# A change to a kernel

A Trainium2 kernel in raw Bass. Each change is traced through the code before it is run; then its result is given, and at the end why.

## The inputs

From the reference program:

~~~python
kernel_name = 'mk_seq_postln_d1_jaxref_r8_73ab13'
~~~

The reference program's inputs, by name, type and shape:

~~~text
L0_attn_x: float32 [2, 1024, 256]
L0_attn_qkv: float32 [256, 768]
L0_attn_o_proj: float32 [256, 256]
L0_attn_gamma: float32 [256]
L0_attn_beta: float32 [256]
L0_ffn_wq: float32 [256, 2048]
L0_ffn_bq: float32 [2048]
L0_ffn_wk: float32 [256, 2048]
L0_ffn_bk: float32 [2048]
L0_ffn_wv: float32 [256, 2048]
L0_ffn_bv: float32 [2048]
L0_ffn_wo: float32 [2048, 256]
L0_ffn_bo: float32 [256]
L0_ffn_ln1_w: float32 [256]
L0_ffn_ln1_b: float32 [256]
L0_ffn_ln2_w: float32 [256]
L0_ffn_ln2_b: float32 [256]
L0_ffn_w_gate: float32 [256, 4]
L0_ffn_we1: float32 [4, 256, 256]
L0_ffn_be1: float32 [4, 256]
L0_ffn_we2: float32 [4, 256, 256]
L0_ffn_be2: float32 [4, 256]
~~~

## The kernel

This version passes the check below. Parts that the changes do not touch are left out, as marked.

~~~python
from contextlib import ExitStack
import numpy as np
import concourse.bass as bass
from concourse import mybir
F32 = mybir.dt.float32
F32R = mybir.dt.float32r
BF16 = mybir.dt.bfloat16
ALU = mybir.AluOpType
ACT = mybir.ActivationFunctionType
AX = mybir.AxisListType
P = 128
BATCH, T, D = 2, 1024, 256
NT = T // P
KD = D // P
HEADS, HD = 16, 128
PAIRS = HEADS // 2
EXPERTS, INNER = 4, 256
EPS = 1e-5
CH = 512
NC = T // CH
TC = CH // P
# ... lines 22 to 24 left out
ROOT_SCALE = float(HD ** -0.25)
# ... lines 26 to 43 left out
VALUES = values_of(LAST) + 1
QK_JC = ((0, 0), (1, 0), (0, 1), (1, 1))
TG = [[i + 1] if i < 4 else [4, i - 3] for i in range(NT)]
LN_VECTORS = (0, 0, 1, 1, 2, 2)
# ... lines 48 to 53 stand in the diff
        self.sem, self.step, self.signalled = sem, step, 0
        self.place = {key: n for n, key in enumerate(order)}
    def at(self, *key):
        return (self.place[key] + 1) * self.step
    def up(self, *key):
        assert self.place[key] == self.signalled, key
        self.signalled += 1
        return self.step
class Steps:
    def __init__(self, sem):
        self.sem, self.n = sem, 0
# ... lines 65 to 67 left out
def build(nc, A):
    with ExitStack() as ctx:
        def sb(name, shape, dt=F32):
            return ctx.enter_context(nc.sbuf_tensor(name, shape, dt))
        def sem(name):
            return ctx.enter_context(nc.semaphore(name))
        def event(name, order, step=1):
            return Event(sem(name), list(order), step)
        spill = nc.dram_tensor("x1_rows", (BATCH, T, D), F32).ap()
        ps_s = ctx.enter_context(nc.psum_tensor("ps_s", [P, 4, CH], F32))
        ps_t = ctx.enter_context(nc.psum_tensor("ps_t", [P, 2, CH], F32))
        ps_m = ctx.enter_context(nc.psum_tensor("ps_m", [P, 2, CH], F32))
        ident = sb("ident", [P, P])
        causal = sb("causal", [P, T], BF16)
        minus_half = sb("minus_half", [P, 2 * TC])
        zero = sb("zero", [P, 1])
        held = sb("held", [P, 1])
        rope = sb("rope", [P, 2, T])
        cos_t, sin_t = rope[:, 0, :], rope[:, 1, :]
        x1_back = rope[:, :, :].rearrange("p a (t d) -> p (a t) d", d=D)
# ... lines 88 to 92 left out
        w_gate = sb("w_gate", [P, KD, EXPERTS])
# ... lines 94 to 102 left out
        acc = sb("acc", [P, BATCH, NT, D])
# ... lines 104 to 111 left out
        prob_s = sb("prob_s", [P, 10 * P])
        prob_b = sb("prob_b", [P, 2, T])
        out_st = prob_b[:, :, :].rearrange("p a (t d) -> p (a t) d", d=D)
# ... lines 115 to 117 left out
        be2 = work[:, 4:6, :].rearrange("p a (e n) -> p (a e) n", n=D)
# ... lines 119 to 135 left out
        var = sb("var", [P, NC, 2, TC])
        recip = sb("recip", [P, NC, TC])
        rstd = sb("rstd", [P, NC, 2, TC])
# ... lines 139 to 153 left out
        comb = sb("comb", [P, BATCH, NT, EXPERTS])
# ... lines 155 to 181 left out
        be2_ld = sem("be2_ld")
# ... lines 183 to 196 left out
        tail_rows_done = sem("tail_rows_done")
        rows_end = event("rows_end", [(*key, t) for key in jobs if key[0] >= END_JOB for t in range(TC)])
# ... lines 199 to 207 left out
        x1_added = event("x1_added", chunks)
# ... lines 209 to 247 left out
        rinv_done = event("rinv_done", [(u, c) for u in range(UNITS) for c in range(NC)])
# ... lines 249 to 258 left out
        gated = event("gated", [(b,) for b in range(BATCH)])
        mid_mm = event("mid_mm", mids)
        gelu_done = event("gelu_done", mids)
        mid_hi_done = event("mid_hi_done", mids)
# ... lines 263 to 270 stand in the diff
        def rows_event(job):
            return rows_dve if job in (0, 1, 4) else rows_act
        def hT_event(job):
# ... lines 274 to 280 left out
        def score_range(i):
            if i < 4:
                return slice(i * CH, i * CH + (i + 1) * P)
            width = (i + 1) * P // 2
            middle = i % 2 * 2 * CH + CH
            return slice(middle - width, middle + width)
        all_scores = ps_s[:, :, :].rearrange("p a n -> p (a n)")
        def probs(i):
            if i < 4:
                first = (0, 1, 3, 6)[i] * P
                return prob_s[:, first:first + (i + 1) * P]
            return prob_b[:, i % 2, 0:(i + 1) * P]
        def transposed(i, j):
            first = 4 * j + (4 if i < 4 else 0)
            return slice(first, first + TG[i][j]), slice(i % 4 * P, (i % 4 + 1) * P)
        def t_bank(u, i, j):
            return ps_t[:, t_mm.place[u, i, j] % 2, :]
        def vec_bank(m):
# ... lines 299 to 304 stand in the diff
            return whole[:, e * CH:(e + 1) * CH]
        def we1_part(n, e, k):
            return flat((qk_hi, qk_lo)[n][:, 0])[:, (2 * e + k) * INNER:(2 * e + k + 1) * INNER]
# ... lines 308 to 326 left out
        def _(pe):
# ... lines 328 to 347 left out
            def product(out, lhs, rhs, first, last):
                for k, (x, y) in enumerate(((0, 0), (0, 1), (1, 0))):
                    ins = pe.matmul(out, lhs[x], rhs[y], start=first and k == 0, stop=last and k == 2)
                return ins
# ... lines 352 to 367 left out
            def fold_product(m):
# ... lines 369 to 373 left out
                for i in range(KD):
                    for d in range(KD):
                        part = slice(d * D + i * P, d * D + (i + 1) * P)
# ... lines 377 to 401 left out
            def project_q(u, x):
# ... lines 403 to 405 left out
                if u < 2:
# ... lines 407 to 410 left out
                    for k in range(KD):
                        if x % 2 == 0 and not u:
                            pe.wait_ge(hT_lo_dve.sem, hT_lo_dve.at(0, c, k))
                        part = slice(j * P, (j + 1) * P)
# ... lines 415 to 467 left out
            def transposes(u, i):
# ... lines 469 to 471 left out
                for j, size in enumerate(TG[i]):
# ... lines 473 to 475 left out
                    for k in range(size):
                        part = slice((4 * j + k) * P, (4 * j + k + 1) * P)
# ... lines 478 to 491 left out
            def outputs(u, c):
# ... lines 493 to 496 left out
                tiles = TC * (c + 1)
# ... lines 498 to 506 left out
            def out_project(u, c, g):
# ... lines 508 to 513 left out
                for t in range(2):
                    tile = slice((2 * g + t) * P, (2 * g + t + 1) * P)
                    last = product(out[:, t * D:(t + 1) * D], (oT_hi[:, tile], oT_lo[:, tile]),
                                   (wo_hi[:, h, :], wo_lo[:, h, :]), True, True)
                last.then_inc(wo_mm.sem, wo_mm.up(u, c, g))
            def bias_row():
                out = take_bank("bob")
                pe.wait_ge(bv_lo_done, 1)
                pe.matmul(out[:, 0:D], ones[:, :], bv_hi[:, :], start=True, stop=False)
                pe.matmul(out[:, 0:D], ones[:, :], bv_lo[:, :], start=False, stop=True).then_inc(bob_mm, 1)
            def gate_logits(b, c):
# ... lines 525 to 528 left out
                for t in range(TC):
                    for k in range(KD):
                        last = pe.matmul(out[:, t * EXPERTS:(t + 1) * EXPERTS], hf[:, k, t * P:(t + 1) * P],
                                         w_gate[:, k, :], start=(k == 0), stop=(k == KD - 1))
                last.then_inc(gate_mm.sem, gate_mm.up(b, c))
            def expert_in(b, u):
                c, e = u // EXPERTS, u % EXPERTS
# ... lines 536 to 539 left out
                for i in range(2):
                    out = take_bank("mid", b, 2 * u + i)
                    part = slice(i * P, (i + 1) * P)
                    for k in range(KD):
                        last = product(out, (we1_part(0, e, k)[:, part], we1_part(1, e, k)[:, part]),
                                       hT(b, k, slice(c * CH, (c + 1) * CH)), k == 0, k == KD - 1)
                    last.then_inc(mid_mm.sem, mid_mm.up(b, 2 * u + i))
            def expert_out(b, u):
                e = u % EXPERTS
                if b == 0 and u < EXPERTS:
                    pe.wait_ge(we_lo.sem, we_lo.at(2, e))
                pe.wait_ge(mid_lo_done.sem, mid_lo_done.at(b, 2 * u + 1))
                for g in range(2):
                    n = 2 * u + g
                    if 16 * b + n >= 4:
                        pe.wait_ge(mixed.sem, 16 * b + n - 3)
                    elif n == 0:
                        pe.wait_ge(exp_done.sem, exp_done.at(LAST, NT - 1))
                    for t in range(2):
                        tile = slice((2 * g + t) * P, (2 * g + t + 1) * P)
                        for i in range(2):
# ... lines 561 to 566 stand in the diff
                fold_weight(1)
                vectors(0)
                warm(0)
                warm(1)
# ... lines 571 to 832 left out
        def _(act):
            def load_weights(m):
                cols = slice(2 * D, 3 * D) if m else slice(0, 2 * D)
                act.dma_start(qkv_st[:, :, cols],
                              A["L0_attn_qkv"].rearrange("(k p) n -> p k n", p=P)[:, :, cols]).then_inc(w_attn_ld[m], 16)
            def load_norm(row, name):
                act.dma_start(norm_st[row:row + 2, :], A[name].rearrange("(r n) -> r n", n=P)).then_inc(norm_ld, 16)
            def double(b, c):
                act.wait_ge(rows_dve.sem, rows_dve.at(b, c, TC - 1))
                x = flat(acc[:, b, tiles_of(c), :])
                act.activation(x, x, ACT.Copy, scale=2.0).then_inc(doubled.sem, doubled.up(b, c))
            def load_proj():
                act.dma_start(op_st, A["L0_attn_o_proj"].rearrange("(k p) n -> p k n", p=P)).then_inc(op_ld, 16)
# ... lines 846 to 851 left out
            def high_fold(m):
                act.wait_ge(fold_mm.sem, fold_mm.at(m))
                dst = (pT_hi[:, 0, :], pT_hi[:, 1, :], pT_hi[:, 2, :], flat(wo_hi[:, :, :]), flat(wv_hi[:, :, :]))[m]
                act.activation(dst, m_bank("fold", m), ACT.Identity,
                               scale=S1_SCALE if m == 0 else 1.0).then_inc(fold_hi.sem, fold_hi.up(m))
            def ln_affine(job, c):
# ... lines 858 to 860 left out
                for k in range(KD):
# ... lines 862 to 869 left out
                    src = m_bank("ln", job, c, k) if job else ps_s[:, KD * c + k, :]
                    act.activation(hf[:, k, :], src, ACT.Identity, bias=ln_b[:, m, k:k + 1],
                                   scale=ln_w[:, m, k:k + 1]).then_inc(ln_f.sem, ln_f.up(job, c, k))
                    if job:
                        act.activation(hT_hi[:, b, k, c * CH:(c + 1) * CH], src, ACT.Identity, bias=ln_b[:, m, k:k + 1],
                                       scale=ln_w[:, m, k:k + 1]).then_inc(hT_hi_act.sem, hT_hi_act.up(job, c, k))
            def ln_rows(job, c):
# ... lines 877 to 881 left out
                for t in range(TC):
                    if job in (2, 3):
                        act.wait_ge(ln_x1.sem, ln_x1.at(job, c, t))
                        ins = act.activation(rows[:, t, :], acc[:, b, TC * c + t, :], ACT.Identity, bias=zero[:, 0:1],
                                             scale=rstd[:, c, 1, t:t + 1])
                    else:
# ... lines 888 to 893 stand in the diff
                    act.wait_ge(stored[c].sem, stored[c].at(0))
                for t in range(TC):
                    ins = act.activation(out_st[:, TC * c + t, :], acc[:, b, TC * c + t, :], ACT.Identity,
                                         bias=nmr[:, c, t:t + 1], scale=rstd[:, c, 0, t:t + 1])
                    ins.then_inc(rows_end.sem, rows_end.up(END_JOB + b, c, t))
# ... lines 899 to 903 left out
            def add_bias(u, x):
# ... lines 905 to 912 left out
                act.activation(qb[:, x % 2, :], m_bank("q", u, x), ACT.Identity,
                               bias=bqk[:, j, head_:head_ + 1]).then_inc(qb_done.sem, qb_done.up(u, x))
# ... lines 915 to 919 left out
            def high_values(s, g):
                act.wait_ge(v_mm.sem, v_mm.at(s, g))
                act.activation(flat(v_hi[:, s % 2, 2 * g:2 * g + 2, :]), m_bank("v", s, g),
                               ACT.Copy).then_inc(v_hi_done.sem, v_hi_done.up(s, g))
            def high_qk_weights(p, h):
# ... lines 925 to 927 left out
                act.activation(wqk_hi[:, h].rearrange("p j k n -> p (j k n)"), wst[:, 0, :], ACT.Copy,
                               scale=ROOT_SCALE).then_inc(wqk_hi_done.sem, wqk_hi_done.up(p, h))
            def high_v_weights(p):
                act.wait_ge(wv_ld.sem, wv_ld.at(p))
                act.wait_ge(v_mm.sem, v_mm.at(2 * p + 1, 3))
                act.activation(flat(wv_hi[:, :, :]), wst[:, 1, :],
# ... lines 934 to 971 left out
            def gelu_mid(b, n):
# ... lines 973 to 977 left out
                act.activation(gelu[:, n % 2, :], m_bank("mid", b, n), ACT.Gelu,
                               bias=be1[:, n // 2 % EXPERTS, n % 2:n % 2 + 1]).then_inc(gelu_done.sem, gelu_done.up(b, n))
            def high_mid(b, n):
                u = n // 2
                act.wait_ge(gelu_done.sem, gelu_done.at(b, n))
                if 8 * b + u >= 2:
                    act.wait_ge(out_mm.sem, 16 * b + 2 * (u - 1))
# ... lines 985 to 1171 left out
            def ends():
# ... lines 1173 to 1263 left out
                gate_exps(1, 1)
                middle(0, 7)
                middle(1, 0)
# ... lines 1267 to 1272 stand in the diff
                middle(1, 6)
                end_rows(0, 1)
                middle(1, 7)
# ... lines 1276 to 1281 left out
        def _(dve):
            def link(ins, links):
                ins.then_inc(links.sem, 1)
                dve.wait_ge(links.sem, links.next())
            def low_fold(m):
                dve.wait_ge(fold_hi.sem, fold_hi.at(m))
                hi = (pT_hi[:, 0, :], pT_hi[:, 1, :], pT_hi[:, 2, :], flat(wo_hi[:, :, :]), flat(wv_hi[:, :, :]))[m]
                lo = (pT_lo[:, 0, :], pT_lo[:, 1, :], pT_lo[:, 2, :], flat(wo_lo[:, :, :]), flat(wv_lo[:, :, :]))[m]
                dve.scalar_tensor_tensor(lo, m_bank("fold", m), S1_SCALE if m == 0 else 1.0, hi.bitcast(F32), ALU.mult,
                                         ALU.subtract).then_inc(fold_lo.sem, fold_lo.up(m))
            def copy_vectors(m):
# ... lines 1293 to 1297 left out
                else:
                    dve.tensor_scalar(flat(bqk[:, :, :]), src[:, n - 2 * HEADS:n], ROOT_SCALE, None, ALU.mult)
                    dve.tensor_copy(vec[:, NORM_ROWS:VEC_ROWS], src[:, 0:n]).then_inc(vec_done, 1)
            def ln_stats(job, c):
                b = job % 2
                for t in range(TC):
                    if t % 2 == 0:
# ... lines 1305 to 1308 left out
                        elif job < END_JOB:
                            dve.wait_ge(bob_added.sem, bob_added.at(b, c))
                        else:
                            dve.wait_ge(mixed.sem, mixed.at(b, 8 * c + 6 + t // 2))
                    last = dve.bn_stats(stats[:, c, t, :], acc[:, b, TC * c + t, :])
                link(last, ln_links)
                dve.tensor_copy(held[:, 0:1], zero[:, 0:1])
# ... lines 1316 to 1318 left out
                last = dve.tensor_scalar(var[:, c, 0, :], mv[:, c, :, 1], EPS, None, ALU.add)
                if job in (2, 3):
                    link(last, ln_links)
                    link(dve.reciprocal(recip[:, c, :], var[:, c, 0, :]), ln_links)
                    link(dve.tensor_tensor(recip[:, c, :], recip[:, c, :], mv[:, c, :, 1], ALU.mult), ln_links)
# ... lines 1324 to 1331 stand in the diff
                dve.tensor_copy(held[:, 0:1], zero[:, 0:1])
# ... lines 1333 to 1344 stand in the diff
            def ln_apply(job, c):
                b = job % 2
                dve.wait_ge(ln_rstd.sem, ln_rstd.at(job, c))
                if job in (2, 3):
                    for t in range(TC):
                        rows_ = acc[:, b, TC * c + t, :]
                        dve.tensor_scalar(rows_, rows_, mv[:, c, t, 0:1], rstd[:, c, 0, t:t + 1], ALU.subtract,
                                          ALU.mult).then_inc(ln_x1.sem, ln_x1.up(job, c, t))
                elif job >= 5:
                    dve.scalar_tensor_tensor(nmr[:, c, :], mv[:, c, :, 0], -1.0, rstd[:, c, 0, :], ALU.mult,
                                             ALU.mult).then_inc(ln_nmr.sem, ln_nmr.up(job, c))
                else:
# ... lines 1357 to 1359 left out
                    for t in range(TC):
                        dve.tensor_scalar(rows[:, t, :], acc[:, b, TC * c + t, :], mv[:, c, t, 0:1], rstd[:, c, 0, t:t + 1],
                                          ALU.subtract, ALU.mult).then_inc(rows_dve.sem, rows_dve.up(job, c, t))
            def split_first(c):
                cols = slice(c * CH, (c + 1) * CH)
# ... lines 1365 to 1370 left out
            def low_first(u, x):
                j, c = QK_JC[x]
                cols = slice(c * CH, (c + 1) * CH)
# ... lines 1374 to 1376 left out
            def rotate(u, x):
# ... lines 1378 to 1385 left out
                dve.scalar_tensor_tensor(qc[:, ring3(u, x), :], m_bank("q", u, x), bqk[:, j, head_:head_ + 1],
                                         cos_t[:, c * CH:(c + 1) * CH], ALU.add,
                                         ALU.mult).then_inc(cos_done.sem, cos_done.up(u, x))
            def low_values(s, g):
                dve.wait_ge(v_hi_done.sem, v_hi_done.at(s, g))
                part = (slice(None), s % 2, slice(2 * g, 2 * g + 2), slice(None))
# ... lines 1392 to 1399 left out
            def add_value_bias(p, h):
                dve.wait_ge(wo_ld.sem, wo_ld.at(p, h))
                scale = bv[:, 2 * p + h:2 * p + h + 1]
                if (p, h) == (0, 0):
                    dve.wait_ge(vec_done, 2)
                    ins = dve.tensor_scalar(bv_sum[:, :], wo_st[:, :], scale, None, ALU.mult)
                else:
                    n = bv_added.place[p, h]
                    dve.wait_ge(bv_added.sem, n)
                    ins = dve.scalar_tensor_tensor(bv_sum[:, :], wo_st[:, :], scale, bv_sum[:, :], ALU.mult, ALU.add)
                ins.then_inc(bv_added.sem, bv_added.up(p, h))
            def add_bias_row():
                dve.wait_ge(bob_mm, 1)
                dve.wait_ge(bo_ld, 16)
                dve.tensor_tensor(bob[:, 0, :], m_bank("bob")[:, 0:D], bo[:, :], ALU.add).then_inc(bob_done, 1)
# ... lines 1415 to 1430 left out
            def invert(u, c):
                dve.wait_ge(exp_done.sem, exp_done.at(u, TC * c + TC - 1))
                dve.reciprocal(rinv[:, u % 2, tiles_of(c)], rsum[:, u % 2, tiles_of(c)]).then_inc(
                    rinv_done.sem, rinv_done.up(u, c))
            def accumulate(u, c, g):
# ... lines 1436 to 1451 left out
                for t in range(2):
                    tile = TC * c + 2 * g + t
                    last = dve.scalar_tensor_tensor(acc[:, b, tile, :], src[:, t * D:(t + 1) * D],
                                                    rinv[:, u % 2, tile:tile + 1], acc[:, b, tile, :], ALU.mult, ALU.add)
                last.then_inc(acc_done.sem, acc_done.up(u, c, g))
            def gate_copy(b, c):
                dve.wait_ge(gate_mm.sem, gate_mm.at(b, c))
                dve.tensor_copy(logit[:, tiles_of(c), :], m_bank("gate", b, c)[:, 0:TC * EXPERTS].rearrange(
                    "p (t e) -> p t e", e=EXPERTS)).then_inc(gate_got.sem, gate_got.up(b, c))
            def gating_1(b):
                wide = [P, NT, EXPERTS]
# ... lines 1463 to 1466 left out
            def gating_2(b):
                wide = [P, NT, EXPERTS]
                dve.wait_ge(gate_exp.sem, gate_exp.at(b, 0))
                link(dve.tensor_reduce(g2[:, :, :], prob4[:, :, :], AX.X, ALU.add), gate_links)
                link(dve.reciprocal(g3[:, :, :], g2[:, :, :]), gate_links)
                link(dve.tensor_tensor(prob4[:, :, :], prob4[:, :, :], g3[:, :, :].to_broadcast(wide), ALU.mult), gate_links)
                for a in range(EXPERTS):
                    if a:
                        last = dve.tensor_tensor(beats[:, :, 0:a, a], prob4[:, :, a:a + 1].to_broadcast([P, NT, a]),
                                                 prob4[:, :, 0:a], ALU.is_gt)
                    if a + 1 < EXPERTS:
                        last = dve.tensor_tensor(beats[:, :, a + 1:, a],
                                                 prob4[:, :, a:a + 1].to_broadcast([P, NT, EXPERTS - 1 - a]),
                                                 prob4[:, :, a + 1:], ALU.is_ge)
                link(last, gate_links)
                link(dve.tensor_reduce(rank[:, :, :], beats[:, :, :, :], AX.X, ALU.add), gate_links)
                dve.tensor_scalar(is1[:, :, :], rank[:, :, :], 0.0, None, ALU.is_equal)
                link(dve.tensor_scalar(is2[:, :, :], rank[:, :, :], 1.0, None, ALU.is_equal), gate_links)
                link(dve.tensor_tensor(rank[:, :, :], prob4[:, :, :], is2[:, :, :], ALU.mult), gate_links)
                dve.tensor_reduce(g4[:, :, :], rank[:, :, :], AX.X, ALU.add)
# ... lines 1487 to 1489 left out
            def gating_3(b):
                wide = [P, NT, EXPERTS]
                dve.wait_ge(gate_exp.sem, gate_exp.at(b, 1))
                link(dve.tensor_scalar(g2[:, :, :], e21[:, :, :], 1.0, None, ALU.add), gate_links)
                link(dve.reciprocal(g3[:, :, :], g2[:, :, :]), gate_links)
                dve.tensor_tensor(is1[:, :, :], is1[:, :, :], g3[:, :, :].to_broadcast(wide), ALU.mult)
# ... lines 1496 to 1516 stand in the diff
                    link(dve.tensor_tensor(halves, halves, be2[:, e:e + 1, :].to_broadcast([P, 2, D]), ALU.add), mix_links)
# ... lines 1518 to 1523 stand in the diff
                    tile = TC * c + 2 * g + t
                    last = dve.scalar_tensor_tensor(acc[:, b, tile, :], bank[:, t * D:(t + 1) * D],
                                                    comb[:, b, tile, e:e + 1], acc[:, b, tile, :], ALU.mult, ALU.add)
                last.then_inc(mixed.sem, mixed.up(b, n))
# ... lines 1528 to 1699 left out
            def ends():
# ... lines 1701 to 1795 left out
                mix(0, 1, 0)
                mix(0, 1, 1)
                gate_copy(1, 0)
                ln_apply(5, 1)
                mix(0, 2, 0)
                gate_copy(1, 1)
                mix(0, 2, 1)
                gating_1(1)
                mix(0, 3, 0)
                mix(0, 3, 1)
                gating_2(1)
                mix(0, 4, 0)
                mix(0, 4, 1)
                ln_stats(6, 0)
                mix(0, 5, 0)
                mix(0, 5, 1)
                mix(0, 6, 0)
                mix(0, 6, 1)
                gating_3(1)
                mix(0, 7, 0)
                ln_apply(6, 0)
                mix(0, 7, 1)
                mix(1, 0, 0)
                mix(1, 0, 1)
                ln_stats(6, 1)
                mix(1, 1, 0)
                mix(1, 1, 1)
                mix(1, 2, 0)
                mix(1, 2, 1)
                ln_apply(6, 1)
                mix(1, 3, 0)
                mix(1, 3, 1)
                mix(1, 4, 0)
                mix(1, 4, 1)
                ln_stats(7, 0)
                ln_apply(7, 0)
                mix(1, 5, 0)
# ... lines 1833 to 1845 stand in the diff
            ends()
        @block.gpsimd
        def _(pool):
            pool.memset(ident[:, :], 0.0)
            pool.memset(zero[:, :], 0.0)
            pool.memset(prob_s[:, 0:P], 0.0)
            pool.memset(causal[:, :], 0.0)
            pool.memset(minus_half[:, :], -0.5).then_inc(const_done, 1)
# ... lines 1854 to 1856 left out
            pool.affine_select(out=prob_s[:, 0:P], in_=prob_s[:, 0:P], compare_op=ALU.is_ge, fill=MASKED,
                               base=0, pattern=[[-1, P]], channel_multiplier=1).then_inc(const_done, 1)
            pool.wait_ge(const_done, 2)
            pool.tensor_copy(causal[:, T - P:T], prob_s[:, 0:P])
            pool.memset(ones[:, :].bitcast(F32), 1.0)
            pool.memset(beats[:, :, :, :], 0.0).then_inc(const_done, 1)
            def ln_power(job, c):
                pool.wait_ge(ln_var.sem, ln_var.at(job, c))
                if 1 <= job <= END_JOB:
                    ready = rows_event(job - 1)
                    pool.wait_ge(ready.sem, ready.at(job - 1, c, TC - 1))
                elif job > END_JOB:
                    pool.wait_ge(rows_end.sem, rows_end.at(job - 1, c, TC - 1))
                n = 2 if job in (2, 3) else 1
                pool.tensor_tensor(flat(rstd[:, c, 0:n, :]), flat(var[:, c, 0:n, :]), minus_half[:, 0:n * TC],
                                   ALU.pow).then_inc(ln_rstd.sem, ln_rstd.up(job, c))
            def tail_power(g):
# ... lines 1874 to 1881 stand in the diff
                for k in range(KD):
                    pool.wait_ge(hT_hi_act.sem, hT_hi_act.at(job, c, k))
                    pool.tensor_tensor(hT_lo[:, b, k, cols], hf[:, k, :], hT_hi[:, b, k, cols].bitcast(F32),
                                       ALU.subtract).then_inc(hT_lo_pool.sem, hT_lo_pool.up(job, c, k))
            def low_v_weights(p):
                pool.wait_ge(wv_hi_done.sem, wv_hi_done.at(p))
                pool.tensor_tensor(flat(wv_lo[:, :, :]), wst[:, 1, :], flat(wv_hi[:, :, :]).bitcast(F32),
# ... lines 1889 to 1893 left out
            def turn(u, x):
# ... lines 1895 to 1898 left out
                pool.tensor_tensor(qs[:, x % 2, :], qs[:, x % 2, :], sin_t[:, c * CH:(c + 1) * CH],
                                   ALU.mult).then_inc(sin_done.sem, sin_done.up(u, x))
                pool.wait_ge(sin_done.sem, sin_done.at(u, x))
                pool.wait_ge(cos_done.sem, cos_done.at(u, x))
                pool.tensor_tensor(qc[:, ring3(u, x), :], qc[:, ring3(u, x), :], qs[:, x % 2, :],
                                   ALU.add).then_inc(rope_done.sem, rope_done.up(u, x))
            def low_qk(u, x):
                j, c = QK_JC[x]
                cols = slice(c * CH, (c + 1) * CH)
# ... lines 1908 to 1914 left out
            def add_row(b, c):
# ... lines 1916 to 1918 left out
                x = acc[:, b, tiles_of(c), :]
                pool.tensor_tensor(x, x, bob[:, :, :].to_broadcast([P, TC, D]),
                                   ALU.add).then_inc(bob_added.sem, bob_added.up(b, c))
            def add_x1(b, c):
                ready = rows_event(4 + b)
                pool.wait_ge(ready.sem, ready.at(4 + b, c, TC - 1))
                pool.wait_ge(x1_ld.sem, x1_ld.at(b))
# ... lines 1926 to 1931 stand in the diff
                pool.tensor_tensor(mid_part(1, u, n % 2), gelu[:, n % 2, :], mid_part(0, u, n % 2).bitcast(F32),
                                   ALU.subtract).then_inc(mid_lo_done.sem, mid_lo_done.up(b, n))
            def low_proj():
# ... lines 1935 to 1991 left out
            def ends():
# ... lines 1993 to 2051 left out
                low_mid(1, 2)
                low_mid(1, 3)
                low_mid(1, 4)
                low_mid(1, 5)
# ... lines 2056 to 2061 stand in the diff
                low_mid(1, 10)
                low_mid(1, 11)
                low_mid(1, 12)
                ln_power(7, 0)
                low_mid(1, 13)
                low_mid(1, 14)
# ... lines 2068 to 2073 stand in the diff
            ends()
        @block.sync
        def _(sp):
            def x_rows(b, c):
                return A["L0_attn_x"][b].rearrange("(t p) d -> p t d", p=P)[:, tiles_of(c), :]
            def load_x(b, c):
                for g in range(2):
                    part = slice(TC * c + 2 * g, TC * c + 2 * g + 2)
                    sp.dma_start(acc[:, b, part, :], x_rows(b, c)[:, 2 * g:2 * g + 2, :]).then_inc(x_ld[b, c, g], 16)
            def load_norm(row, name):
                sp.dma_start(norm_st[row:row + 2, :], A[name].rearrange("(r n) -> r n", n=P)).then_inc(norm_ld, 16)
            def load_bias(row, name):
                sp.dma_start(bias_st[row:row + HEADS, :], A[name].rearrange("(r n) -> r n", n=P)).then_inc(bias_ld, 16)
            def load_rest():
                sp.wait_ge(w_attn_ld[1], 16)
            def load_be1():
                sp.dma_start(bias_st[0:2 * EXPERTS, :], A["L0_ffn_be1"].rearrange("e (i p) -> (e i) p", p=P)).then_inc(bias_ld, 16)
            def load_rope():
                for dst, src in ((cos_t, A["rope_cos"]), (sin_t, A["rope_sin"])):
                    sp.dma_start(dst, src).then_inc(rope_ld, 16)
            def load_qk_weights(p, h):
                cols = slice((2 * p + h) * HD, (2 * p + h + 1) * HD)
                if (p, h) != (0, 0):
                    sp.wait_ge(wqk_lo_done.sem, wqk_lo_done.place[p, h])
                for j, name in enumerate(("wq", "wk")):
                    sp.dma_start(wqk_st[:, j], A["L0_ffn_" + name][:, cols].rearrange("(k p) n -> p k n", p=P)).then_inc(wqk_ld.sem, 16)
                wqk_ld.up(p, h)
            def load_v_weights(p):
                cols = slice(2 * p * HD, 2 * (p + 1) * HD)
                if p:
                    sp.wait_ge(wv_lo_done.sem, p)
                sp.dma_start(wv_st, A["L0_ffn_wv"][:, cols].rearrange("(k p) n -> p k n", p=P)).then_inc(wv_ld.sem, wv_ld.up(p))
            def load_o_weights(p, h):
                n = wo_ld.place[p, h]
                if n:
                    sp.wait_ge(wo_lo_done.sem, n)
                    sp.wait_ge(bv_added.sem, n)
                sp.dma_start(wo_st[:, :], A["L0_ffn_wo"][(2 * p + h) * HD:(2 * p + h + 1) * HD, :]).then_inc(wo_ld.sem, wo_ld.up(p, h))
            def swap(u, x):
                sp.wait_ge(qb_done.sem, qb_done.at(u, x))
                before = q_before(u, x, 2)
                if before:
                    sp.wait_ge(rope_done.sem, rope_done.at(*before))
                half = HD // 2
                sp.dma_start(qs[0:half, x % 2, :], qb[half:HD, x % 2, :]).then_inc(swap_of(u, x).sem, 16)
                sp.dma_start(qs[half:HD, x % 2, :], qb[0:half, x % 2, :]).then_inc(swap_of(u, x).sem, 16)
                swap_of(u, x).up(u, x)
            def dram_rows(x, b, c):
                return x[b].rearrange("(t p) d -> p t d", p=P)[:, tiles_of(c), :]
            def keep_x1(b, c):
                sp.wait_ge(ln_x1.sem, ln_x1.at(2 + b, c, TC - 1))
                sp.dma_start(dram_rows(spill, b, c), acc[:, b, tiles_of(c), :]).then_inc(spilled[b, c], 16)
            def load_x1(b):
                for c in range(NC):
                    sp.wait_ge(spilled[b, c], 16)
                if b == 0:
                    sp.wait_ge(rope_done.sem, rope_done.at(LAST, 3))
                else:
                    sp.wait_ge(x1_added.sem, x1_added.at(0, 1))
                sp.dma_start(x1_back, spill[b].rearrange("(t p) d -> p t d", p=P)).then_inc(x1_ld.sem, x1_ld.up(b))
            def load_expert(m, e):
                n = we_hi.place[m, e]
                if n >= 2:
                    sp.wait_ge(we_lo.sem, n - 1)
                else:
                    sp.wait_ge(wqk_lo_done.sem, wqk_lo_done.at(PAIRS - 1, 1))
                    sp.wait_ge(wv_lo_done.sem, wv_lo_done.at(PAIRS - 1))
                src = A["L0_ffn_we1" if m == 1 else "L0_ffn_we2"][e].rearrange("(k p) n -> p k n", p=P)
                sp.dma_start(wst[:, e % 2, :].rearrange("p (k n) -> p k n", k=KD), src).then_inc(we_ld[e % 2].sem, we_ld[e % 2].up(m, e))
            def load_be2():
                sp.wait_ge(qk_lo_done.sem, qk_lo_done.at(LAST, 3))
# ... lines 2145 to 2160 stand in the diff
                    sp.dma_start(w_gate[:, k, :], A["L0_ffn_w_gate"][k * P:(k + 1) * P, :]).then_inc(moe_ld, 16)
            def start():
                load_x(0, 0)
                load_norm(6, 'L0_attn_beta')
# ... lines 2165 to 2208 left out
            def ends():
# ... lines 2210 to 2224 left out
                load_expert(1, 2)
                load_expert(1, 3)
                load_x1(0)
                load_x1(1)
# ... lines 2229 to 2235 stand in the diff
                head(u)
            ends()
_INS = ["L0_attn_x", "L0_attn_qkv", "L0_attn_o_proj", "L0_attn_gamma", "L0_attn_beta", "L0_ffn_wq", "L0_ffn_bq",
        "L0_ffn_wk", "L0_ffn_bk", "L0_ffn_wv", "L0_ffn_bv", "L0_ffn_wo", "L0_ffn_bo", "L0_ffn_ln1_w", "L0_ffn_ln1_b",
        "L0_ffn_ln2_w", "L0_ffn_ln2_b", "L0_ffn_w_gate", "L0_ffn_we1", "L0_ffn_be1", "L0_ffn_we2", "L0_ffn_be2"]
def _rope_tables():
    inv = (np.float32(1.0) / np.float32(THETA) ** (np.arange(0, HD, 2, dtype=np.float32) / np.float32(HD))).astype(np.float32)
    angle = np.concatenate([inv, inv])[:, None] * np.arange(T, dtype=np.float32)[None, :]
    sign = np.where(np.arange(HD) < HD // 2, -1.0, 1.0).astype(np.float32)[:, None]
    return np.cos(angle).astype(np.float32), (np.sin(angle) * sign).astype(np.float32)
def kernel(**inputs):
# ... lines 2247 to 2255 left out
    dram["out"] = nc.dram_tensor("out_rows", (BATCH, T, D), F32, kind="ExternalOutput").ap()
# ... lines 2257 to 2259 left out
~~~

## The check

Each version is built for the chip and then run in the instruction-level simulator with its race detector on. The run must end, and the outputs must be finite and agree with the reference within bounds. A version can fail by a data race, a semaphore race, a deadlock, NaN or inf, wrong values, a read of memory that it has not written, or a refusal by the build. The simulator fills memory that was never written with NaN and refuses most reads of bytes that still belong to an earlier tile.

## Change 1, to the kernel above

~~~diff
--- before.py
+++ after.py
@@ -48,6 +48,7 @@
 LN_JOBS = 6
 END_JOB = 6
 LAST_EXPERT = (BATCH - 1, NC * EXPERTS - 1)
+TAIL = ((0, 1), (2,), (3,))
 VEC_ROWS, NORM_ROWS = 68, 12
 class Event:
     def __init__(self, sem, order, step=1):
@@ -263,8 +264,12 @@
         mid_lo_done = event("mid_lo_done", mids)
         out_mm = event("out_mm", mids)
         mixed = event("mixed", mids)
-        bias2 = sem("bias2")
+        bias_scaled = sem("bias_scaled")
+        bias_added = sem("bias_added")
+        tile_mm = sem("tile_mm")
+        tile_mixed = sem("tile_mixed")
         mix_links = Steps(sem("mix_links"))
+        tail_stored = sem("tail_stored")
         stored = [event(f"stored_{c}", [(b,) for b in range(BATCH)], 32) for c in range(NC)]
         def flat(x):
             return x.rearrange("p a n -> p (a n)")
@@ -299,6 +304,7 @@
             return ps_t[:, 1, m * P:(m + 1) * P]
         def tiles_of(c):
             return slice(TC * c, TC * (c + 1))
+        scaled = prob_s[:, 0:T]
         def we_dst(m, e, n):
             x = ((qk_hi, qk_lo), (v_hi, v_lo))[m - 1][n]
             whole = x[:, 0].rearrange("p a n -> p (a n)")
@@ -561,6 +567,8 @@
                             last = product(ps_s[:, n % 4, t * D:(t + 1) * D],
                                            (mid_part(0, u, i)[:, tile], mid_part(1, u, i)[:, tile]),
                                            (we2_part(0, e, i), we2_part(1, e, i)), i == 0, i == 1)
+                        if (b, u) == LAST_EXPERT and (g, t) == (1, 0):
+                            last.then_inc(tile_mm, 1)
                     last.then_inc(out_mm.sem, out_mm.up(b, n))
             def start():
                 fold_weight(0)
@@ -888,6 +896,14 @@
                         ins = act.activation(rows[:, t, :], acc[:, b, TC * c + t, :], ACT.Identity,
                                              bias=nmr[:, c, t:t + 1], scale=rstd[:, c, 0, t:t + 1])
                     ins.then_inc(rows_act.sem, rows_act.up(job, c, t))
+            def scale_bias():
+                b, e = LAST_EXPERT[0], EXPERTS - 1
+                act.wait_ge(be2_ld, 16)
+                act.wait_ge(gated.sem, gated.at(b))
+                for t in range(TC):
+                    ins = act.activation(scaled[:, t * D:(t + 1) * D], be2[:, e, :], ACT.Identity, bias=zero[:, 0:1],
+                                         scale=comb[:, b, TC + t, e:e + 1])
+                ins.then_inc(bias_scaled, 1)
             def end_rows(b, c):
                 act.wait_ge(ln_nmr.sem, ln_nmr.at(END_JOB + b, c))
                 if b:
@@ -1267,6 +1283,7 @@
                 middle(1, 1)
                 middle(1, 2)
                 middle(1, 3)
+                scale_bias()
                 end_rows(0, 0)
                 middle(1, 4)
                 middle(1, 5)
@@ -1324,8 +1341,11 @@
                     last = dve.tensor_scalar(var[:, c, 1, :], recip[:, c, :], EPS, None, ALU.add)
                 last.then_inc(ln_var.sem, ln_var.up(job, c))
             def tail_stats(g):
-                tiles = (2 * g, 2 * g + 1)
-                dve.wait_ge(mixed.sem, mixed.at(1, 14 + g))
+                tiles = TAIL[g]
+                if g == 1:
+                    dve.wait_ge(tile_mixed, 1)
+                else:
+                    dve.wait_ge(mixed.sem, mixed.at(1, 14 if g == 0 else 15))
                 for t in tiles:
                     last = dve.bn_stats(stats[:, 1, t, :], acc[:, 1, TC + t, :])
                 link(last, ln_links)
@@ -1333,12 +1353,13 @@
                 for t in tiles:
                     last = dve.bn_aggr(mv[:, 1, t, :], stats[:, 1, t, :])
                 link(last, ln_links)
-                part = slice(2 * g, 2 * g + 2)
+                part = slice(tiles[0], tiles[-1] + 1)
                 dve.tensor_scalar(var[:, 1, 0, part], mv[:, 1, part, 1], EPS, None, ALU.add).then_inc(tail_var, 1)
             def tail_rows(g):
                 dve.wait_ge(tail_rstd, g + 1)
-                dve.wait_ge(stored[1].sem, stored[1].at(0))
-                for t in (2 * g, 2 * g + 1):
+                if g == 0:
+                    dve.wait_ge(stored[1].sem, stored[1].at(0))
+                for t in TAIL[g]:
                     last = dve.tensor_scalar(out_st[:, TC + t, :], acc[:, 1, TC + t, :], mv[:, 1, t, 0:1],
                                              rstd[:, 1, 0, t:t + 1], ALU.subtract, ALU.mult)
                 last.then_inc(tail_rows_done, 1)
@@ -1496,21 +1517,25 @@
                 link(dve.tensor_tensor(g4[:, :, :], e21[:, :, :], g3[:, :, :], ALU.mult), gate_links)
                 link(dve.tensor_tensor(is2[:, :, :], is2[:, :, :], g4[:, :, :].to_broadcast(wide), ALU.mult), gate_links)
                 dve.tensor_tensor(comb[:, b, :, :], is1[:, :, :], is2[:, :, :], ALU.add).then_inc(gated.sem, gated.up(b))
-            def mix_bias(b, u):
-                c, e = u // EXPERTS, u % EXPERTS
-                dve.wait_ge(mixed.sem, mixed.at(b, 2 * u - 1))
-                for t in range(TC):
-                    tile = TC * c + t
-                    last = dve.scalar_tensor_tensor(acc[:, b, tile, :], be2[:, e, :], comb[:, b, tile, e:e + 1],
-                                                    acc[:, b, tile, :], ALU.mult, ALU.add)
-                last.then_inc(bias2, 1)
+            def mix_tile(t):
+                b, (c, e) = LAST_EXPERT[0], (NC - 1, EXPERTS - 1)
+                if t == 2:
+                    dve.wait_ge(tile_mm, 1)
+                    dve.wait_ge(mixed.sem, mixed.at(b, 13))
+                else:
+                    dve.wait_ge(out_mm.sem, out_mm.at(b, 15))
+                tile = TC * c + t
+                ins = dve.scalar_tensor_tensor(acc[:, b, tile, :], ps_s[:, 3, (t - 2) * D:(t - 1) * D],
+                                               comb[:, b, tile, e:e + 1], acc[:, b, tile, :], ALU.mult, ALU.add)
+                if t == 2:
+                    ins.then_inc(tile_mixed, 1)
+                else:
+                    ins.then_inc(mixed.sem, mixed.up(b, 15))
             def mix(b, u, g):
                 c, e, n = u // EXPERTS, u % EXPERTS, 2 * u + g
                 bank = ps_s[:, n % 4, :]
                 dve.wait_ge(out_mm.sem, out_mm.at(b, n))
-                if (b, u) == LAST_EXPERT:
-                    dve.wait_ge(bias2, 1)
-                else:
+                if (b, u) != LAST_EXPERT:
                     if n == 0 and b == 0:
                         dve.wait_ge(be2_ld, 16)
                     halves = bank.rearrange("p (t d) -> p t d", d=D)
@@ -1518,6 +1543,8 @@
                 if e == 0:
                     dve.wait_ge(gated.sem, gated.at(b))
                     dve.wait_ge(x1_added.sem, x1_added.at(b, c))
+                    if c and b:
+                        dve.wait_ge(bias_added, 1)
                 else:
                     dve.wait_ge(mixed.sem, mixed.at(b, n - 2))
                 for t in range(2):
@@ -1833,13 +1860,15 @@
                 mix(1, 5, 1)
                 mix(1, 6, 0)
                 mix(1, 6, 1)
-                mix_bias(1, 7)
                 mix(1, 7, 0)
                 tail_stats(0)
-                mix(1, 7, 1)
+                mix_tile(2)
                 tail_stats(1)
+                mix_tile(3)
+                tail_stats(2)
                 tail_rows(0)
                 tail_rows(1)
+                tail_rows(2)
             start()
             for u in range(3, LAST - 2):
                 head(u)
@@ -1874,8 +1903,8 @@
                 pool.wait_ge(tail_var, g + 1)
                 if g == 0:
                     pool.wait_ge(rows_end.sem, rows_end.at(END_JOB, 1, TC - 1))
-                part = slice(2 * g, 2 * g + 2)
-                pool.tensor_tensor(rstd[:, 1, 0, part], var[:, 1, 0, part], minus_half[:, 0:2],
+                part = slice(TAIL[g][0], TAIL[g][-1] + 1)
+                pool.tensor_tensor(rstd[:, 1, 0, part], var[:, 1, 0, part], minus_half[:, 0:len(TAIL[g])],
                                    ALU.pow).then_inc(tail_rstd, 1)
             def ln_low(job, c):
                 b, cols = job % 2, slice(c * CH, (c + 1) * CH)
@@ -1926,6 +1955,12 @@
                 x = flat(acc[:, b, tiles_of(c), :])
                 pool.tensor_tensor(x, x, flat(x1_back[:, tiles_of(c), :]),
                                    ALU.add).then_inc(x1_added.sem, x1_added.up(b, c))
+            def add_scaled():
+                b, c = LAST_EXPERT[0], NC - 1
+                pool.wait_ge(bias_scaled, 1)
+                pool.wait_ge(x1_added.sem, x1_added.at(b, c))
+                x = flat(acc[:, b, tiles_of(c), :])
+                pool.tensor_tensor(x, x, scaled, ALU.add).then_inc(bias_added, 1)
             def low_mid(b, n):
                 pool.wait_ge(mid_hi_done.sem, mid_hi_done.at(b, n))
                 u = n // 2
@@ -2056,6 +2091,7 @@
                 low_mid(1, 6)
                 low_mid(1, 7)
                 add_x1(1, 1)
+                add_scaled()
                 low_mid(1, 8)
                 ln_power(6, 1)
                 low_mid(1, 9)
@@ -2068,6 +2104,7 @@
                 low_mid(1, 15)
                 tail_power(0)
                 tail_power(1)
+                tail_power(2)
             start()
             for u in range(3, LAST - 2):
                 head(u)
@@ -2145,16 +2182,21 @@
                 sp.dma_start(flat(be2), A["L0_ffn_be2"].rearrange("e n -> (e n)").partition_broadcast(P)).then_inc(be2_ld, 16)
             def store(b, c):
                 for g in range(2):
-                    if (b, c) == (1, 1):
-                        sp.wait_ge(tail_rows_done, g + 1)
-                    else:
-                        sp.wait_ge(rows_end.sem, rows_end.at(END_JOB + b, c, 2 * g + 1))
+                    sp.wait_ge(rows_end.sem, rows_end.at(END_JOB + b, c, 2 * g + 1))
                     sp.dma_start(dram_rows(A["out"], b, c)[:, 2 * g:2 * g + 2, :],
                                  out_st[:, TC * c + 2 * g:TC * c + 2 * g + 2, :]).then_inc(stored[c].sem, 16)
                 stored[c].up(b)
+            def store_tail():
+                b, c = LAST_EXPERT[0], NC - 1
+                for g, tiles in enumerate(TAIL):
+                    sp.wait_ge(tail_rows_done, g + 1)
+                    part = slice(tiles[0], tiles[-1] + 1)
+                    sp.dma_start(dram_rows(A["out"], b, c)[:, part, :],
+                                 out_st[:, TC * c + tiles[0]:TC * c + tiles[-1] + 1, :]).then_inc(tail_stored, 16)
             def finish():
-                for c in range(NC):
-                    sp.wait_ge(stored[c].sem, stored[c].at(1))
+                sp.wait_ge(stored[0].sem, stored[0].at(1))
+                sp.wait_ge(stored[1].sem, stored[1].at(0))
+                sp.wait_ge(tail_stored, 16 * len(TAIL))
             def load_vectors():
                 sp.dma_start(bo[:, :], A["L0_ffn_bo"].partition_broadcast(P)).then_inc(bo_ld, 16)
                 for k in range(KD):
@@ -2229,7 +2271,7 @@
                 store(0, 0)
                 store(1, 0)
                 store(0, 1)
-                store(1, 1)
+                store_tail()
                 finish()
             start()
             for u in range(3, LAST - 2):
~~~

### Trace

1. The hunks in order.
- `TAIL = ((0, 1), (2,), (3,))`: tail groups of tiles for batch 1, chunk 1.
- Semaphores: `bias2` goes; `bias_scaled`, `bias_added`, `tile_mm`, `tile_mixed`, `tail_stored` come.
- `scaled = prob_s[:, 0:T]`: 1024 fp32 columns of the 1280 in `prob_s`.
- PE `expert_out`: an extra increment of `tile_mm` at (g, t) = (1, 0) of the last expert.
- ACT `scale_bias`: writes `scaled` from `be2` and `comb`; placed after `middle(1, 3)`.
- DVE `tail_stats`, `tail_rows`: three groups; `mix_bias` goes, `mix_tile` comes; `mix` changes its waits.
- Pool `tail_power` for three groups; `add_scaled` after `add_x1(1, 1)`.
- SP `store_tail`, and `finish` with new waits.

2. PE. For u=7, g=1, n=15, bank 15 % 4 = 3. At t=0, i=1 `last` is the third matmul of the product, and it gets `tile_mm`; at t=1 another instruction gets `out_mm`. No instruction carries two increments. t=0 fills columns 0:256 of bank 3, t=1 columns 256:512.

3. Does DVE read bank 3 while PE writes it? `mix_tile(2)` waits `tile_mm` ≥ 1 only, then reads `ps_s[:, 3, 0:D]`. The next PE instructions are t=1's six matmuls to `ps_s[:, 3, D:2*D]`, on the same 128 partitions of the same bank. Nothing makes them wait for `mix_tile(2)`: the printed loop has its waits at the head of `g`, before t. The only PE wait there is `mixed ≥ 16*1+15-3 = 28`, met by mix (1, 5, 1), long before. So the DVE read of bank 3 and the PE writes to bank 3 are unordered.

4. Could another line put the t=1 matmuls before the read? `mix_tile(2)` waits also `mixed.at(1, 13)` = 30, and it stands on the DVE queue after `mix(1, 7, 0)` and `tail_stats(0)`. `mix(1, 7, 0)` waits `out_mm.at(1, 14)`, the end of g=0, which PE passes before g=1. None of these waits on `out_mm.at(1, 15)`. DVE's own work may in time outlast the six matmuls, but no semaphore says so. The Trainium skill's PSUM page states that two engines on one bank and quadrant at the same time raise a collision, disjoint columns included. The change's own purpose is that tile 2 be read while tile 3 is still being multiplied.

5. The accumulation bits: t=1's first matmul has start at i == 0 and k == 0, which clears the bits of bank 3. Tile 2's data stays, since the PSUM page says only bits are cleared. So values are unhurt in themselves; the trouble is the access overlap.

6. `scaled` over `prob_s`. Earlier readers are the transposes of attention scores with i < 4; `scale_bias` runs on ACT after `gated.at(1)`, which follows gating of batch 1, after all attention units. `gated.at(1)` comes after DVE's `gating_3(1)`, whose inputs are the gate logits of a normalised x, behind all accumulations. PE transposes reading `prob_s` precede by data those accumulations. Ordered.

7. `be2` = `work[:, 4:6, :]`, loaded under `be2_ld` ≥ 16 by one DMA. ACT waits for it. `comb` is `[P, BATCH, NT, EXPERTS]`, index (1, 4+t, 3), a [P, 1] fp32 scale: legal. `zero` is set at the start. The ACT instructions complete in order on their queue, yet only the last signals; the PSUM page calls ScalarE's queue strict FIFO, and the same form of one increment on the last of a loop serves `acc_done` and `mixed`.

8. Deadlock through ACT: `scale_bias` waits for `gated.at(1)`, from DVE `gating_3(1)`, which sits after mix(0, 6, 1) and before mix(0, 7, 0). mix(0, 6, 1) needs batch 0's middles, done by ACT before `middle(1, 0)`. `gate_exp` for batch 1: `gate_exps(1, 1)` stands before `middle(0, 7)`. `ln_stats(6, 0)` is ahead of it on DVE and needs mixed (0, 7), reached by then. No cycle with `middle(1, 4)` onward.

9. Pool: `add_scaled` waits `bias_scaled` 1 and `x1_added.at(1, 1)`, its own predecessor. Before it are `low_mid(1, 6)` and `low_mid(1, 7)`, which need ACT's `middle(1, 3)`, just ahead of `scale_bias`. After it `low_mid(1, 8)` needs `middle(1, 4)`. `end_rows(0, 0)` on ACT waits `ln_nmr` of job 6, whose `ln_power(6, 0)` is in an unprinted part of Pool's list; the printed part after `add_scaled` holds only `ln_power(6, 1)`. It closes as far as printed.

10. Consumer: `mix` with e == 0, c = 1, b = 1 waits `bias_added` ≥ 1: u=4, both g. Those are the first DVE writes to batch 1, chunk 1 after `add_x1`; later mixes chain by `mixed.at(b, n - 2)`. Without a bias step, last `mix(1, 7, 0)` waits `mixed.at(1, 12)` = 29, ordering tiles 0 and 1. `mix_tile(2)` and `mix_tile(3)` follow `mixed.at(1, 13)`. Bias: be2[3] * comb added once to all four tiles, others fold inside `mix`. Values agree.

11. `mixed` counting: `mix(1, 7, 0)` ups place 14, `mix_tile(3)` place 15; the Event assertion holds. `tail_stats(0)` waits 31, group 1 waits `tile_mixed` 1, group 2 waits 32. Matches.

12. `tail_var`, `tail_rstd`, `tail_rows_done` count 1, 2, 3; Pool `part` slices are 0:2, 2:3, 3:4, lengths 2, 1, 1 from `len(TAIL[g])`. `mv[:, 1, part, 1]` for a single tile is [P, 1]: same rank as the output. `tail_rows(0)` waits `stored[1].at(0)` = 32; later groups follow it on DVE.

13. `store_tail` uses tiles 0:2, 2:3, 3:4 of `dram_rows`, three increments of 16, and `finish` waits 48. `stored[1]` now sees only 32 from store(0, 1), and finish waits for 32. Closed. All DMAs on `tail_stored` are waited for at the total.

14. Forecast. Everything but step 3 closes. The DVE read of `ps_s[:, 3, 0:D]` under `tile_mm` alone meets PE writes to the other half of the same bank, with no semaphore between them; the PSUM rule counts that as a collision at the bank, not the address. The race detector should report it, provided that it judges at the bank, which the check's wording includes. A timing in which the DVE arrives late would still leave the pair unordered. Expected failure: a data race, in PSUM bank 3.

Verdict before the run: it fails with a data race (chance of passing: 9 in 100).

### Result

The version failed with a data race.

~~~text
PsumBankConflict: PSUM bank conflict (core 0): DVE READ(ps_s) and the earlier PE WRITE(ps_s) both use PSUM bank 3, partitions 0-31, and nothing orders them: the earlier instruction is PE instruction #7109 and engine DVE is only synchronized with PE instructions through #7103.
Prior Instruction I-9076 :  PE Matmult out=[dt.float32@ps_s_set+1792:[[2048, 128], [1, 256]]] in=[dt.float32r@v_hi_set+1792:[[4096, 128], [1, 256]], dt.float32r@qk_lo_set+2944:[[4096, 128], [1, 128]]] start_tensor_calc=False stop_tensor_calc=True tile_size=(128, 128) tile_position=(0, 0)  update:S[out_mm]++1
Current Instruction I-15669 : DVE TensorScalarPtr wait:S[mixed]>=30 out=[dt.float32@acc_set+3584:[[4096, 128], [1, 256]]] in=[dt.float32@ps_s_set+1536:[[2048, 128], [1, 256]], dt.float32@comb_set+59:[[64, 128], [1, 1]], dt.float32@acc_set+3584:[[4096, 128], [1, 256]]] op0=AluOpType.mult reverse0=False op1=AluOpType.add reverse1=False apply_transpose=False is_tensor_scalar_addr=False is_scalar_tensor_tensor=True is_tensor_tensor_scan=False negate_second_output=False  update:S[tile_mixed]++1
~~~

## Trying a fix

Step 3 found it: PE #7109 is the last t=1 matmul (`ps_s+1792`), while `tile_mm` synchronizes DVE only through #7103 (`ps_s+1536`), both bank 3. Keeping the overlap needs tile 3 in another bank; bank 0 is free once `mix(1, 6, 0)` raises `mixed` to 29.

~~~diff
--- before.py
+++ after.py
@@ -565,9 +565,11 @@
                         tile = slice((2 * g + t) * P, (2 * g + t + 1) * P)
                         for i in range(2):
-                            last = product(ps_s[:, n % 4, t * D:(t + 1) * D],
+                            bank = 0 if (b, n, t) == (1, 15, 1) else n % 4
+                            last = product(ps_s[:, bank, t * D:(t + 1) * D],
                                            (mid_part(0, u, i)[:, tile], mid_part(1, u, i)[:, tile]),
                                            (we2_part(0, e, i), we2_part(1, e, i)), i == 0, i == 1)
                         if (b, u) == LAST_EXPERT and (g, t) == (1, 0):
                             last.then_inc(tile_mm, 1)
+                            pe.wait_ge(mixed.sem, mixed.at(b, 12))
                     last.then_inc(out_mm.sem, out_mm.up(b, n))
             def start():
@@ -1526,5 +1528,5 @@
                     dve.wait_ge(out_mm.sem, out_mm.at(b, 15))
                 tile = TC * c + t
-                ins = dve.scalar_tensor_tensor(acc[:, b, tile, :], ps_s[:, 3, (t - 2) * D:(t - 1) * D],
+                ins = dve.scalar_tensor_tensor(acc[:, b, tile, :], ps_s[:, 3 if t == 2 else 0, (t - 2) * D:(t - 1) * D],
                                                comb[:, b, tile, e:e + 1], acc[:, b, tile, :], ALU.mult, ALU.add)
                 if t == 2:
~~~

Tile 2 stays in bank 3 and tile 3 goes to bank 0, so `mix_tile(2)` shares no bank with the t=1 matmuls. The new PE wait for 29 covers the last use of bank 0; `mix(1, 6, 0)` needs only `out_mm` for n=12, so no cycle arises. `mix_tile(3)` reads the same columns of bank 0 after `out_mm` 32. The remaining risk is a second fault in the tail or in `scaled`, hidden by this one. Chance of passing: 88 in 100.

The patched version passed the check.

The run confirms that the two tiles no longer meet in one bank, with nothing hidden behind that fault in the simulator; the patched version was not run on a chip. It cures the fault and keeps the early read of tile 2. It adds one order: the t=1 matmuls now wait for `mix(1, 6, 0)`, which the reuse of bank 0 requires. The try's words that `mix(1, 6, 0)` "needs only `out_mm` for n=12" are too strong: it also waits for `mixed` ≥ 27 and for its own `mix_links` step, and it stands behind earlier work on the DVE queue. None of these needs the t=1 matmuls, so no cycle arises. The run did not test the new wait and the bank change separately.

## Why change 1 failed

The rule that decides is in the message and on the Trainium skill's PSUM page: a conflict goes by bank and quadrant, not by address, so disjoint columns do not help. Before the change, `mix(1, 7, 1)` read both halves only after `out_mm.at(1, 15)`, behind the last write to the bank.

On a chip an actual overlap would raise `PSUM_COLLISION` and can return wrong data; not run.

The trace in hindsight. Step 3 decided it, and step 4's `mixed` ≥ 30 holds.

Steps 3, 9, 11 and 14 hold a false statement. Step 11: "`mix(1, 7, 0)` ups place 14, `mix_tile(3)` place 15"; the places are 30 and 31, as 16 keys of batch 0 come first. Its waits of 31 and 32 are right. Step 3 says that `mix_tile(2)` waits "`tile_mm` ≥ 1 only", and step 14 repeats "under `tile_mm` alone"; it also waits for `mixed` ≥ 30, as step 4 says, which does not order the pair. Step 9 says that the printed part after `add_scaled` "holds only `ln_power(6, 1)`"; it also holds `ln_power(7, 0)`. Step 14 says that the check's wording includes judging at the bank; the check names a data race and says nothing of banks.

Step 6 rests on left-out readers of `prob_s`, and its list omits two printed ones, Pool's `affine_select` and `tensor_copy` at the start. Step 7 leans on strict FIFO and on the `acc_done` and `mixed` pattern, which is DVE's, not ACT's. The result settles step 14's doubt whether the detector judges by bank. The passing run of the patched version bears out the other closures in the simulator only.

To carry over. When a change signals after part of a PSUM bank so that another engine can read it early, check whether TensorE still writes the rest of that bank and quadrants; disjoint columns are not enough, so use another bank or other quadrants, once the earlier accesses there are done, or wait for the last write. The same rule holds for any two different engines that access PSUM, reads against reads included.
